# A change to a kernel

A Trainium2 kernel in raw Bass. Each change is traced through the code before it is run; then its result is given, and at the end why.

## The inputs

The reference program's inputs, by name, type and shape:

~~~text
x: float32 [4, 512, 512]
ctx_1024: float32 [4, 512, 256]
g_xattn: float32 [2]
g_ffn: float32 [2]
L0_xattn_in_proj_w: float32 [512, 256]
L0_xattn_conv_w: float32 [512, 1, 4]
L0_xattn_conv_b: float32 [512]
L0_xattn_x_proj_w: float32 [48, 512]
L0_xattn_dt_proj_w: float32 [512, 16]
L0_xattn_dt_proj_b: float32 [512]
L0_xattn_A_log: float32 [512, 16]
L0_xattn_D: float32 [512]
L0_ffn_w1: float32 [2048, 512]
L0_ffn_w2: float32 [512, 2048]
L1_xattn_Wq: float32 [128, 256]
L1_xattn_bq: float32 [128]
L1_xattn_Wk: float32 [128, 256]
L1_xattn_bk: float32 [128]
L1_ffn_proj1: float32 [2048, 512]
L1_ffn_proj1_bias: float32 [2048]
L1_ffn_proj2: float32 [512, 2048]
L1_ffn_proj2_bias: float32 [512]
L1_ffn_gate_w: float32 [512, 8]
~~~

## The kernel

This version passes the check below. Parts that the changes do not touch are left out, as marked.

~~~python
from contextlib import ExitStack
import numpy as np
import concourse.bass as bass
from concourse import mybir
F32 = mybir.dt.float32
BF16 = mybir.dt.bfloat16
ALU = mybir.AluOpType
ACT = mybir.ActivationFunctionType
AX = mybir.AxisListType
P = 128
B = 4
L = 512
D = 512
C = 256
FF = 2048
NS = 16
R = 16
TAPS = 4
T = L // P
J = D // P
KC = C // P
FT = FF // P
FC = FF // 512
HALF = 2
W = HALF * L
HN = NS * (J // HALF)
SCANBUFS = 3
DECAYBUFS = 3
RING = 4
PAD = TAPS - 1
LN_EPS = 1e-5
Q_EPS = 1e-5
MAGIC = 1.5 * 2.0 ** 23
SLOTS = 15
PC_CONVW, PC_CONVB, PC_DTB, PC_D, PC_ALOG = 0, TAPS, TAPS + 1, TAPS + 2, TAPS + 3
PC_N = TAPS + 3 + NS
SCAN_SLOTS = {4: (0, None), 5: (1, 2), 6: (3, 4), 7: (5, 6), 8: (7, 8), 9: (9, 10), 10: (11, 12), 11: (13, 14), 12: (15, None)}
QK_SLOT = 5
ATT_SLOTS = {6: 0, 7: 1, 8: 2, 9: 3}
ATT_LAST_SLOT = 10
ZSTAT_SLOT = 10
ZS_SLOT = 12
GATE_SLOT = 13
QUANT_SLOT = 14
DT_BANKS = (0, 1, 5, 6)
FFN_UP = {5: (None, 0), **{6 + i: (2 * i + 1, 2 * i + 2) for i in range(FT // 2 - 1)}, 13: (FT - 1, None)}
FFN_DOWN = {6: (0, None), **{7 + i: (2 * i + 1, 2 * i + 2) for i in range(FT // 2 - 1)}, 14: (None, FT - 1)}
def state_at(slot, which):
    return SCAN_SLOTS[slot][which] if slot in SCAN_SLOTS else None
class Tally:
    def __init__(self, sem, per):
        self.sem, self.per, self.n = sem, per, 0
    def start(self):
        assert self.n in (0, self.per), (self.n, self.per)
        self.n = 0
    def link(self, eng, b, ins):
        self.n += 1
        ins.then_inc(self.sem, 1)
        eng.wait_ge(self.sem, b * self.per + self.n)
def program(nc, x_d, ctxT_d, ipw_d, xpw_d, dtw_d, pch_d, w1_d, w2_d, wqk_d, bqk_d, ffn_d, b1_d, b2_d, gate_d,
            ident_d, identb_d, pick_d, out_d):
    with ExitStack() as ctx:
        def sb(name, shape, dt=F32):
            return ctx.enter_context(nc.sbuf_tensor(name, shape, dt))
        def sem(name):
            return ctx.enter_context(nc.semaphore(name))
        banks = [ctx.enter_context(nc.psum_tensor(f"bank{i}", [P, 512], F32)) for i in range(8)]
        ident = sb("ident", [P, P])
        identb = sb("identb", [P, P], BF16)
        pick = sb("pick", [P, 2 * NS], BF16)
        ones = sb("ones", [P, P])
        expo = sb("expo", [P, 2])
        ipw = sb("ipw", [P, KC, D])
        xpw = sb("xpw", [P, J, P])
        dtw = sb("dtw", [R, D])
        pch = sb("pch", [P, J, PC_N])
        a_neg = sb("a_neg", [P, J, NS])
# ... lines 78 to 80 left out
        b2 = sb("b2", [P, D])
        gates = sb("gates", [P, 4])
        w1q = sb("w1q", [P, J, FF], BF16)
        w2q = sb("w2q", [P, FT, D], BF16)
        wsum = sb("wsum", [P, 2])
        wstat = sb("wstat", [P, 2, 4])
        ring = sb("ring", [P, RING, 2 * D])
        ctxT = sb("ctxT", [P, KC, L])
# ... lines 89 to 94 left out
        work = sb("work", [P, SCANBUFS, HALF, L])
# ... lines 96 to 108 left out
        stage = sb("stage", [P, 4 * FF])
# ... lines 110 to 117 left out
        zs = (xn, qk)
        fst = sb("fst", [P, T, 24])
        bf_bank = [banks[i][:, :].bitcast(BF16) for i in range(8)]
        s_const = sem("s_const")
        s_stage = sem("s_stage")
        s_ctx = sem("s_ctx")
        s_x = sem("s_x")
# ... lines 125 to 127 left out
        s_ones = sem("s_ones")
        s_aneg = sem("s_aneg")
        s_gates = sem("s_gates")
        s_b2 = sem("s_b2")
        s_wsq = sem("s_wsq")
        s_wmean = sem("s_wmean")
        s_wms = sem("s_wms")
        s_wstat = sem("s_wstat")
        s_wscaled = sem("s_wscaled")
        s_wq = sem("s_wq")
        s_pad = sem("s_pad")
        s_inproj = sem("s_inproj")
        s_inprojc = sem("s_inprojc")
# ... lines 141 to 160 left out
        s_scan = sem("s_scan")
        s_hc = sem("s_hc")
        s_acc = sem("s_acc")
        s_qkmm = sem("s_qkmm")
        s_qk = sem("s_qk")
        s_emm = sem("s_emm")
        s_emax = sem("s_emax")
# ... lines 168 to 174 left out
        s_y = sem("s_y")
# ... lines 176 to 209 left out
        pool_f = Tally(sem("pool_f"), 2 * T)
        dve_w = Tally(sem("dve_w"), 0)
        consts = (
            (ipw[:], ipw_d.rearrange("(k p) e -> p k e", p=P)),
            (pch[:], pch_d.rearrange("(j p) c -> p j c", p=P)),
            (xpw[:], xpw_d.rearrange("(k p) e -> p k e", p=P)),
            (gates[:], gate_d), (dtw[:], dtw_d), (pick[:], pick_d), (ident[:], ident_d), (identb[:], identb_d),
            (bqk[:], bqk_d), (b1[:], b1_d), (b2[:], b2_d),
            (wqk[:, :, 0, :], wqk_d[0].rearrange("(k p) e -> p k e", p=P)),
            (wqk[:, :, 1, :], wqk_d[1].rearrange("(k p) e -> p k e", p=P)),
        )
        const_wait = len(consts) * 16
        carried = {e: sem(f"s_carried_{e}") for e in ("dve", "pool")}
        def carry_wait(eng, name):
            eng.sem_inc(carried[name], 1)
        block = ctx.enter_context(nc.Block())
        @block.sync
        def _(sp):
            def load_ring(slot, f):
                sp.dma_start(ring[:, slot, :], ffn_d[f]).then_inc(s_ring[slot], 16)
            sp.dma_start(ctxT[:], ctxT_d[0].rearrange("(k p) l -> p k l", p=P)).then_inc(s_ctx, 16)
            for dst, src in consts:
                sp.dma_start(dst, src).then_inc(s_const, 16)
            sp.dma_start(xres[:], x_d[0].rearrange("(t p) d -> p t d", p=P)).then_inc(s_x, 16)
            sp.dma_start(stage[:].rearrange("p (k f) -> p k f", k=J),
# ... lines 235 to 240 left out
            def load_context(b):
                sp.wait_ge(s_qkmm, (b - 1) * 2 + 2)
                sp.dma_start(ctxT[:], ctxT_d[b].rearrange("(k p) l -> p k l", p=P)).then_inc(s_ctx, 16)
# ... lines 244 to 266 left out
        def _(pe):
# ... lines 268 to 275 left out
            def bcast_next(b, slot, which, i):
                n = state_at(slot, which)
                if n is not None and n + 1 < NS:
                    scan_bcast(b, n + 1, i)
            def att_transpose(b, j):
                pe.wait_ge(s_eprob, b * J + j + 1)
                for k in range(J):
                    last = pe.transpose(banks[1][:, k * P:(k + 1) * P], ex[:, k * P:(k + 1) * P], ident[:])
                last.then_inc(s_eT, 1)
# ... lines 285 to 332 left out
            def q_transposes(b, ts):
                for t in ts:
                    pe.wait_ge(s_q1, b * T + t + 1)
                    if t:
                        pe.wait_ge(s_qT, b * T + t)
                    else:
                        pe.wait_ge(s_x1, b * T + T - 1)
                    for k in range(J):
                        last = pe.transpose(bf_bank[1][:, k * P:(k + 1) * P], q1[:, t % 2, k * P:(k + 1) * P], identb[:])
                    last.then_inc(s_q1T, 1)
# ... lines 343 to 422 left out
                                     start=f == 0, stop=f == FT - 1)
                last.then_inc(s_fmm2, 1)
            def middle(b, m, prev, scans, rest):
                if rest:
                    up1(b, 3, range(FC - 1))
                    down1(b, 1)
                    up1(b, 3, (FC - 1,))
                    norm_transpose(b, 0)
                    transpose_h(b, 2)
                if scans:
                    low_rank(m)
                if rest:
                    down1(b, 2)
                    norm_transpose(b, 1)
                    transpose_h(b, 3)
                if scans:
                    step_sizes(m, prev)
                if rest:
                    attend(b, 0)
                    down1(b, 3)
                if scans:
                    scan_bcast(m, 0, 0)
                if rest:
                    norm_transpose(b, 2)
                    attend(b, 1)
                if scans:
                    scan_bcast(m, 0, 1)
                if rest:
                    norm_transpose(b, 3)
                    attend(b, 2)
            def pass_(b, scans, rest=True):
                m, prev = (b + 1, b) if rest else (0, None)
                for slot in range(SLOTS):
# ... lines 456 to 502 left out
                        if slot == 5:
                            norm_transpose(b, 7)
                        f_up(b, ups[1])
                    if scans:
                        bcast_next(m, slot, 1, 0)
                        if slot == GATE_SLOT:
                            gate_transposes(m, (2, 3))
# ... lines 510 to 514 left out
                            q_transposes(m, (0, 1))
                    if rest:
                        f_down(b, downs[1])
                    if scans and slot == QUANT_SLOT:
                        q_transposes(m, (2, 3))
            def weights(slot):
                if slot == 4:
                    weight_mean(0)
                if slot == 9:
                    weight_mean(1)
            def weight_mean(i):
                pe.wait_ge(s_wsq, i + 1)
                pe.matmul(banks[3][:, i:i + 1], ones[:], wsum[:, i:i + 1], start=True, stop=True).then_inc(s_wmean, 1)
            pe.wait_ge(s_const, const_wait)
            pe.wait_ge(s_ones, 2)
            pass_(None, True, rest=False)
            pe.wait_ge(s_wq, 8)
            with pe.Fori(0, B - 1) as i:
# ... lines 533 to 535 left out
        def _(act):
# ... lines 537 to 607 left out
                    act.wait_ge(s_dbuP, prev * NS + NS)
                copy_bc(b, 0, i)
            def middle(b, m, prev, scans, rest):
                if rest:
                    gelu1(b, 3)
                    norm_copy(b, 0)
                    h_copy(b, 2)
                if scans:
                    low_rank_copy(m, prev)
                if rest:
                    norm_copy(b, 1)
                    h_copy(b, 3)
                if scans:
                    softplus(m, prev)
                    first_copy(m, prev, 0)
                if rest:
                    norm_copy(b, 2)
                if scans:
                    first_copy(m, prev, 1)
                if rest:
                    norm_copy(b, 3)
# ... lines 629 to 685 left out
            def pass_(b, scans, rest=True):
                m, prev = (b + 1, b) if rest else (0, None)
                for slot in range(SLOTS):
# ... lines 689 to 718 left out
                    if rest:
                        if slot < 2:
                            h_copy(b, slot)
                    else:
                        weights(slot)
                    if scans:
                        if slot == 1:
# ... lines 726 to 745 left out
                        if slot == QUANT_SLOT:
                            q_copy(m, range(T))
            def weights(slot):
                if slot == 4:
                    square(0, w1q[:].rearrange("p a b -> p (a b)"))
                if 5 <= slot < 7:
                    quantise(0, 2 * (slot - 5))
                    quantise(0, 2 * (slot - 5) + 1)
                if slot == 9:
                    square(1, w2q[:].rearrange("p a b -> p (a b)"))
                if 10 <= slot < 14:
                    quantise(1, slot - 10)
            act.wait_ge(s_const, const_wait)
            act.activation(gates[:], gates[:], ACT.Tanh).then_inc(s_gates, 1)
            act.activation(a_neg[:], pch[:, :, PC_ALOG:], ACT.Exp).then_inc(s_aneg, 1)
            act.wait_ge(s_aneg, 1)
            act.activation(a_neg[:], a_neg[:], ACT.Copy, scale=-1.0).then_inc(s_aneg, 1)
            act.wait_ge(s_aneg, 2)
            act.wait_ge(s_gates, 1)
            def square(i, junk):
                act.wait_ge(s_stage, 16 * (i + 1))
                act.activation(junk, stage[:], ACT.Square, accum_out=wsum[:, i:i + 1]).then_inc(s_wsq, 1)
                act.wait_ge(s_wsq, i + 1)
            def quantise(i, c):
                dst = (w1q if i == 0 else w2q)[:].rearrange("p a b -> p (a b)")
                act.wait_ge(s_wscaled, 4 * i + c + 1)
                act.activation(dst[:, c * FF:(c + 1) * FF], stage[:, c * FF:(c + 1) * FF], ACT.Copy,
                               bias=-MAGIC).then_inc(s_wq, 1)
            pass_(None, True, rest=False)
            with act.Fori(0, B - 1) as i:
                pass_(i, True)
            pass_(B - 1, False)
        @block.vector
        def _(dve):
            def half_step(b, n, p):
                s = 2 * n + p
                js = slice(p * HALF, (p + 1) * HALF)
                w3 = work[:, s % SCANBUFS, :, :]
                flat = w3.rearrange("p a l -> p (a l)")
                if p == 0:
                    dve.wait_ge(s_bcc, b * 2 * NS + 2 * n + 1)
                    if s >= SCANBUFS:
                        dve.wait_ge(s_acc, b * HN + s - SCANBUFS + 1)
                    dve.tensor_tensor(w3, du[:, js, :], bcast[:, n % 2, :].unsqueeze(1).broadcast_to([P, HALF, L]),
                                      ALU.mult).then_inc(s_dbu, 1)
                    dve.wait_ge(s_dbu, b * NS + n + 1)
                else:
                    dve.wait_ge(s_dbuP, b * NS + n + 1)
                dve.wait_ge(s_decay, b * HN + s + 1)
                dve.tensor_tensor_scan(flat, decay[:, s % DECAYBUFS, :, :].rearrange("p a l -> p (a l)"), flat, 0.0,
                                       ALU.mult, ALU.add).then_inc(s_scan, 1)
                dve.wait_ge(s_scan, b * HN + s + 1)
                dve.wait_ge(s_bcc, b * 2 * NS + 2 * n + 2)
                dve.tensor_tensor(w3, w3, ccast[:, n % 2, :].unsqueeze(1).broadcast_to([P, HALF, L]),
                                  ALU.mult).then_inc(s_hc, 1)
            def convolve(b, j):
                if j == 0:
                    dve_p.start()
                dve.wait_ge(s_inprojc, b * J + j + 1)
                for k in range(TAPS - 1):
                    ins = dve.scalar_tensor_tensor(u[:, j, :], xpad[:, j % 2, k:k + L], pch[:, j, k:k + 1],
                                                   u[:, j, :], ALU.mult, ALU.add)
                    if k < TAPS - 2:
                        dve_p.link(dve, b, ins)
                    else:
                        ins.then_inc(s_conv, 1)
# ... lines 812 to 833 left out
                dve.wait_ge(s_dt, b * 2 + p + 1)
                dve.tensor_tensor(du[:, js, :], dt[:, js, :], u[:, js, :], ALU.mult).then_inc(s_du, 1)
            def middle(b, m, scans, rest):
                if rest:
                    h_scale(b, 2)
                    norm_apply(b, 0)
                    h_quant(b, 2)
                    second(b, 1)
                    h_scale(b, 3)
                if scans:
                    split(m)
                if rest:
                    norm_apply(b, 1)
                    h_quant(b, 3)
                    second(b, 2)
                if scans:
                    softplus_max(m)
                if rest:
                    norm_apply(b, 2)
                if scans:
                    softplus_tmp(m)
                if rest:
                    second(b, 3)
                    third(b, 0)
                if scans:
                    softplus_sum(m, 0)
                if rest:
                    norm_apply(b, 3)
                if scans:
                    softplus_sum(m, 1)
            def half(b, slot, which, p):
                if state_at(slot, which) is not None:
                    half_step(b, state_at(slot, which), p)
            def energy_max(b, slot):
                if slot in ATT_SLOTS:
                    j = ATT_SLOTS[slot]
                    dve.wait_ge(s_emm, b * J + j + 1)
                    dve.tensor_reduce(ast[:, j, 0:1], banks[1][:], AX.X, ALU.max, negate=True).then_inc(s_emax, 1)
            def mixer_last(b, prev, slot):
                if slot == ZSTAT_SLOT:
                    dve.wait_ge(s_x, b * 16 + 16)
                    for j in range(J):
                        dve_m.link(dve, b, dve.bn_stats(zst[:, j, 0:6], xres[:, j, :]))
                        carry_wait(dve, "dve")
                        dve.bn_aggr(zst[:, j, 6:8], zst[:, j, 0:6]).then_inc(s_zst, 1)
                if slot in ATT_SLOTS:
                    att_probs(b, slot)
                if slot == GATE_SLOT:
                    for p in range(2):
                        js = slice(p * HALF, (p + 1) * HALF)
                        dve.wait_ge(s_zs, b * J + (p + 1) * HALF)
                        dve.wait_ge(s_acc, b * HN + HN - 1 + p)
                        dve.tensor_tensor(u[:, js, :], u[:, js, :], zs[p][:, :, :], ALU.mult).then_inc(s_y, 1)
                    for t in range(T):
                        first_sum(b, t)
                        if t == T - 2:
                            quantise(b, 0)
                if slot == QUANT_SLOT:
                    for t in range(1, T):
                        quantise(b, t)
# ... lines 894 to 901 left out
            def quantise(b, t):
                st = mst[:, t, :]
                dve.wait_ge(s_x1rs, b * T + t + 1)
                if t:
                    dve.wait_ge(s_q1, b * T + t)
                dve_m.link(dve, b, dve.tensor_scalar(x1n, xres[:, t, :], st[:, 6:7], st[:, 9:10],
                                                     ALU.subtract, ALU.mult))
                dve_m.link(dve, b, dve.tensor_reduce(st[:, 10:11], x1n, AX.X, ALU.max, apply_absolute_value=True))
                dve_m.link(dve, b, dve.tensor_scalar(st[:, 11:12], st[:, 10:11], Q_EPS, 1.0 / 127.0,
                                                     ALU.max, ALU.mult))
                dve_m.link(dve, b, dve.reciprocal(st[:, 12:13], st[:, 11:12]))
                dve.tensor_scalar(st[:, 13:14], st[:, 11:12], wstat[:, 0, 2:3], None, ALU.mult)
                dve_m.link(dve, b, dve.tensor_scalar(x1n, x1n, st[:, 12:13], MAGIC, ALU.mult, ALU.add))
                if t >= 2:
                    dve.wait_ge(s_q1T, b * T + t - 1)
                dve.tensor_scalar(q1[:, t % 2, :], x1n, MAGIC, 127.0, ALU.subtract, ALU.min).then_inc(s_q1, 1)
# ... lines 918 to 922 left out
            def norm(b, i):
                t = i % T
                st = fst[:, t, 8:18]
                dve_f.link(dve, b, dve.bn_stats(st[:, 0:6], xb[:, t, :]))
                carry_wait(dve, "dve")
                dve.bn_aggr(st[:, 6:8], st[:, 0:6]).then_inc(s_lnst, 1)
            def norm_apply(b, i):
                t = i % T
                st = fst[:, t, 8:18]
                dve.wait_ge(s_lnrs, b * 2 * T + i + 1)
                if i >= 2:
                    dve.wait_ge(s_xnT, b * 2 * T + i - 1)
                dve.tensor_scalar(xn[:, i % 2, :], xb[:, t, :], st[:, 6:7], st[:, 9:10],
                                  ALU.subtract, ALU.mult).then_inc(s_xn, 1)
            def h_scale(b, t):
                st = fst[:, t, :]
                dve.wait_ge(s_gelu, b * T * FC + (t + 1) * FC)
                dve_f.link(dve, b, dve.tensor_reduce(st[:, 0:1], h[t % 2], AX.X, ALU.max, apply_absolute_value=True))
                dve_f.link(dve, b, dve.tensor_scalar(st[:, 1:2], st[:, 0:1], Q_EPS, 1.0 / 127.0, ALU.max, ALU.mult))
                dve.reciprocal(st[:, 2:3], st[:, 1:2]).then_inc(s_hsc, 1)
            def h_quant(b, t):
                dve.wait_ge(s_hr, b * T + t + 1)
                if t:
                    dve.wait_ge(s_hqT, b * 2 * T + 2 * t)
                dve.tensor_scalar(hq[:], h[t % 2], MAGIC, 127.0, ALU.subtract, ALU.min).then_inc(s_hq, 1)
# ... lines 948 to 971 left out
            dve.sem_inc(s_x4, 1)
            dve.memset(decay[:, :, :, 0:1], 0.0).then_inc(s_pad, 1)
            dve.wait_ge(s_pad, 2)
            dve.wait_ge(s_const, const_wait)
            dve.wait_ge(s_gates, 1)
            dve.tensor_scalar(b2[:], b2[:], gates[:, 3:4], None, ALU.mult).then_inc(s_b2, 1)
            def weight_scale(i, c):
                w = stage[:, c * FF:(c + 1) * FF]
                dve.wait_ge(s_wstat, i + 1)
                dve_w.link(dve, 0, dve.tensor_scalar(w, w, wstat[:, i, 1:2], 1.0, ALU.mult, ALU.min))
                dve.tensor_scalar(w, w, -1.0, MAGIC, ALU.max, ALU.add).then_inc(s_wscaled, 1)
            def weight_mean(i):
                dve.wait_ge(s_wmean, i + 1)
                dve.tensor_scalar(wstat[:, i, 0:1], banks[3][:, i:i + 1], 1.0 / (FF * D), Q_EPS,
                                  ALU.mult, ALU.max).then_inc(s_wms, 1)
            def weights(slot):
                if slot == 4:
                    weight_mean(0)
                if 5 <= slot < 7:
                    weight_scale(0, 2 * (slot - 5))
                    weight_scale(0, 2 * (slot - 5) + 1)
                if slot == 9:
                    weight_mean(1)
                if 10 <= slot < 14:
                    weight_scale(1, slot - 10)
            def pass_(b, scans, rest=True):
                m, prev = (b + 1, b) if rest else (0, None)
                if rest:
                    dve_f.start()
                if scans:
                    dve_m.start()
                for slot in range(SLOTS):
                    if slot == 3:
                        middle(b, m, scans, rest)
                    if rest:
                        if slot < 2:
                            h_scale(b, slot)
                        if slot == 4:
                            third(b, 1)
                            norm_apply(b, 4)
                        if slot == 5:
                            norm_apply(b, 6)
                    if scans:
                        if slot == 0:
                            convolve(m, 0)
                        if slot == 1:
                            convolve(m, 2)
                        half(m, slot, 0, 0)
                    if rest:
                        if slot < 2:
                            h_quant(b, slot)
                        if slot == 1:
                            second(b, 0)
                        if slot == 4:
                            third(b, 2)
                            third(b, 3)
                    else:
                        weights(slot)
                    if scans:
                        if slot == 0:
                            convolve(m, 1)
                        if slot == 1:
                            convolve(m, 3)
                        half(m, slot, 0, 1)
                        energy_max(m, slot)
                    if rest:
                        if slot == 4:
                            norm_apply(b, 5)
                        if slot == 5:
                            norm_apply(b, 7)
                    if scans:
                        half(m, slot, 1, 0)
                        half(m, slot, 1, 1)
                        mixer_last(m, prev, slot)
                    if rest and slot == SLOTS - 1:
                        fourth(b)
# ... lines 1048 to 1052 left out
        def _(pool):
            def softplus_log(b):
                for p in range(2):
                    pool.wait_ge(s_sptmp, b * 2 + p + 1)
                    pool.tensor_tensor(sptmp[p], work[:, p, :, :], sptmp[p], ALU.subtract).then_inc(s_log, 1)
            def start_sum(b):
                for j in range(J):
                    if j % HALF == 0:
                        pool.wait_ge(s_du, b * 2 + j // HALF + 1)
                    carry_wait(pool, "pool")
                    pool.tensor_scalar(u[:, j, :], u[:, j, :], pch[:, j, PC_D:PC_D + 1], 1.0,
                                       ALU.mult, ALU.mult).then_inc(s_accin, 1)
                pool.wait_ge(s_accin, b * J + J)
                state_input(b, 0)
            def middle(b, m, scans, rest):
                if rest:
                    h_round(b, 2)
                    norm(b, 1)
                    h_round(b, 3)
                    norm(b, 2)
                if scans:
                    softplus_log(m)
                if rest:
                    norm(b, 3)
                    norm(b, 4)
                if scans:
                    start_sum(m)
            def rsqrt(tally, b, tmp, var, eps, out, last=None):
                carry_wait(pool, "pool")
                tally.link(pool, b, pool.tensor_scalar(tmp, var, eps, 1.0, ALU.add, ALU.mult))
                ins = pool.tensor_tensor(out, tmp, expo[:, 0:1], ALU.pow)
                if last is None:
                    tally.link(pool, b, ins)
                else:
                    ins.then_inc(last, 1)
            def state_input(b, n):
                s = 2 * n + 1
                pool.wait_ge(s_bcc, b * 2 * NS + 2 * n + 1)
                if s >= SCANBUFS:
                    pool.wait_ge(s_acc, b * HN + s - SCANBUFS + 1)
                pool.tensor_tensor(work[:, s % SCANBUFS, :, :], du[:, HALF:, :],
                                   bcast[:, n % 2, :].unsqueeze(1).broadcast_to([P, HALF, L]), ALU.mult)\
                    .then_inc(s_dbuP, 1)
            def accumulate(b, n, p):
                s = 2 * n + p
                js = slice(p * HALF, (p + 1) * HALF)
                pool.wait_ge(s_hc, b * HN + s + 1)
                if s >= 2:
                    pool.wait_ge(s_acc, b * HN + s - 1)
                pool.tensor_tensor(u[:, js, :], u[:, js, :], work[:, s % SCANBUFS, :, :], ALU.add).then_inc(s_acc, 1)
            def half(b, slot, which, p):
                n = state_at(slot, which)
                if n is not None:
                    accumulate(b, n, p)
                    if p == 0 and n + 1 < NS:
                        state_input(b, n + 1)
            def mixer_last(b, slot):
                if slot == ZSTAT_SLOT:
                    for j in range(J):
                        st = zst[:, j, :]
                        pool.wait_ge(s_zst, b * J + j + 1)
                        rsqrt(pool_m, b, st[:, 8:9], st[:, 7:8], LN_EPS, st[:, 9:10])
                        carry_wait(pool, "pool")
                        pool.tensor_scalar(st[:, 10:11], st[:, 6:7], st[:, 9:10], -1.0, ALU.mult,
                                           ALU.mult).then_inc(s_zrs, 1)
                if slot == GATE_SLOT:
                    for t in range(T):
                        st = mst[:, t, :]
                        pool.wait_ge(s_x1st, b * T + t + 1)
                        rsqrt(pool_m, b, st[:, 8:9], st[:, 7:8], LN_EPS, st[:, 9:10], s_x1rs)
            def norm(b, i):
                st = fst[:, i % T, 8:18]
                pool.wait_ge(s_lnst, b * 2 * T + i + 1)
                rsqrt(pool_f, b, st[:, 8:9], st[:, 7:8], LN_EPS, st[:, 9:10], s_lnrs)
            def h_round(b, t):
                pool.wait_ge(s_hsc, b * T + t + 1)
                carry_wait(pool, "pool")
                pool.tensor_scalar(h[t % 2], h[t % 2], fst[:, t, 2:3], MAGIC, ALU.mult, ALU.add).then_inc(s_hr, 1)
            def bias(b, t):
                pool.wait_ge(s_xn, b * 2 * T + T + t + 1)
                if t == 0:
                    pool.wait_ge(s_b2, 1)
                pool.tensor_tensor(xb[:, t, :], xb[:, t, :], b2[:], ALU.add).then_inc(s_x3b, 1)
            pool.memset(expo[:, 0:1], -0.5).then_inc(pool_s.sem, 1)
            pool.memset(expo[:, 1:2], 0.5).then_inc(s_ones, 1)
            pool.wait_ge(pool_s.sem, 1)
            pool.wait_ge(s_ones, 2)
            pool_s.n = 1
            pool.wait_ge(s_const, const_wait)
            def weight_rms(i):
                st = wstat[:, i, :]
                pool.wait_ge(s_wms, i + 1)
                pool_s.link(pool, 0, pool.tensor_tensor(st[:, 1:2], st[:, 0:1], expo[:, 0:1], ALU.pow))
                pool_s.link(pool, 0, pool.tensor_tensor(st[:, 2:3], st[:, 0:1], expo[:, 1:2], ALU.pow))
                if i == 0:
                    pool.sem_inc(s_wstat, 1)
                else:
                    pool.wait_ge(s_gates, 1)
                    carry_wait(pool, "pool")
                    pool.tensor_scalar(st[:, 3:4], st[:, 2:3], 1.0, gates[:, 2:3], ALU.mult, ALU.mult)\
                        .then_inc(s_wstat, 1)
            def weights(slot):
                if slot == 4:
                    weight_rms(0)
                if slot == 9:
                    weight_rms(1)
            def pass_(b, scans, rest=True):
                m = b + 1 if rest else 0
                if rest:
                    pool_f.start()
                if scans:
                    pool_m.start()
                for slot in range(SLOTS):
                    if slot == 3:
                        middle(b, m, scans, rest)
                    if rest:
                        if slot < 2:
                            h_round(b, slot)
                        if slot == 4:
                            norm(b, 5)
                        if slot == 5:
                            bias(b, 2)
                    else:
                        weights(slot)
                    if scans:
                        half(m, slot, 0, 0)
                    if rest:
                        if slot == 1:
                            norm(b, 0)
                        if slot == 4:
                            norm(b, 6)
                            norm(b, 7)
                            bias(b, 0)
                        if slot == 5:
                            bias(b, 3)
                    if scans:
                        half(m, slot, 0, 1)
                    if rest:
                        if slot == 4:
                            bias(b, 1)
                    if scans:
                        half(m, slot, 1, 0)
                        half(m, slot, 1, 1)
                        mixer_last(m, slot)
            pass_(None, True, rest=False)
            with pool.Fori(0, B - 1) as i:
                pass_(i, True)
            pass_(B - 1, False)
def kernel(x, ctx_1024, g_xattn, g_ffn, L0_xattn_in_proj_w, L0_xattn_conv_w, L0_xattn_conv_b, L0_xattn_x_proj_w,
# ... lines 1202 to 1209 left out
    rank, rest = xp[:R].T, xp[R:].T
# ... lines 1211 to 1239 left out
    args = [nc.dram_tensor(name, a.shape, mybir.dt.from_np(a.dtype), kind="ExternalInput").ap()
            for name, a in arrays.items()]
    out = nc.dram_tensor("out_dram", (B, L, D), F32, kind="ExternalOutput").ap()
# ... lines 1243 to 1246 left out
~~~

## The check

Each version is built for the chip and then run in the instruction-level simulator with its race detector on. The run must end, and the outputs must be finite and agree with the reference within bounds. A version can fail by a data race, a semaphore race, a deadlock, NaN or inf, wrong values, a read of memory that it has not written, or a refusal by the build. The simulator fills memory that was never written with NaN and refuses most reads of bytes that still belong to an earlier tile.

## Change 1, to the kernel above

~~~diff
--- before.py
+++ after.py
@@ -42,6 +42,9 @@
 ZS_SLOT = 12
 GATE_SLOT = 13
 QUANT_SLOT = 14
+WEIGHT_SLOTS = (({3: (0, 1), 4: (2,), 5: (3,)}, {6: (0, 1), 7: (2, 3)}),
+                ({9: (0, 1), 10: (2, 3)}, {11: (0, 1), 12: (2, 3)}))
+SUM_BANKS = (4, 5)
 DT_BANKS = (0, 1, 5, 6)
 FFN_UP = {5: (None, 0), **{6 + i: (2 * i + 1, 2 * i + 2) for i in range(FT // 2 - 1)}, 13: (FT - 1, None)}
 FFN_DOWN = {6: (0, None), **{7 + i: (2 * i + 1, 2 * i + 2) for i in range(FT // 2 - 1)}, 14: (None, FT - 1)}
@@ -69,7 +72,7 @@
         identb = sb("identb", [P, P], BF16)
         pick = sb("pick", [P, 2 * NS], BF16)
         ones = sb("ones", [P, P])
-        expo = sb("expo", [P, 2])
+        expo = sb("expo", [P, 3])
         ipw = sb("ipw", [P, KC, D])
         xpw = sb("xpw", [P, J, P])
         dtw = sb("dtw", [R, D])
@@ -82,7 +85,7 @@
         gates = sb("gates", [P, 4])
         w1q = sb("w1q", [P, J, FF], BF16)
         w2q = sb("w2q", [P, FT, D], BF16)
-        wsum = sb("wsum", [P, 2])
+        wsum = sb("wsum", [P, 2, 4])
         wstat = sb("wstat", [P, 2, 4])
         ring = sb("ring", [P, RING, 2 * D])
         ctxT = sb("ctxT", [P, KC, L])
@@ -118,6 +121,7 @@
         zs = (xn, qk)
         fst = sb("fst", [P, T, 24])
         bf_bank = [banks[i][:, :].bitcast(BF16) for i in range(8)]
+        s_first = sem("s_first")
         s_const = sem("s_const")
         s_stage = sem("s_stage")
         s_ctx = sem("s_ctx")
@@ -134,6 +138,7 @@
         s_wms = sem("s_wms")
         s_wstat = sem("s_wstat")
         s_wscaled = sem("s_wscaled")
+        s_wclip = sem("s_wclip")
         s_wq = sem("s_wq")
         s_pad = sem("s_pad")
         s_inproj = sem("s_inproj")
@@ -161,6 +166,7 @@
         s_scan = sem("s_scan")
         s_hc = sem("s_hc")
         s_acc = sem("s_acc")
+        s_sum = sem("s_sum")
         s_qkmm = sem("s_qkmm")
         s_qk = sem("s_qk")
         s_emm = sem("s_emm")
@@ -210,8 +216,6 @@
         pool_f = Tally(sem("pool_f"), 2 * T)
         dve_w = Tally(sem("dve_w"), 0)
         consts = (
-            (ipw[:], ipw_d.rearrange("(k p) e -> p k e", p=P)),
-            (pch[:], pch_d.rearrange("(j p) c -> p j c", p=P)),
             (xpw[:], xpw_d.rearrange("(k p) e -> p k e", p=P)),
             (gates[:], gate_d), (dtw[:], dtw_d), (pick[:], pick_d), (ident[:], ident_d), (identb[:], identb_d),
             (bqk[:], bqk_d), (b1[:], b1_d), (b2[:], b2_d),
@@ -219,6 +223,11 @@
             (wqk[:, :, 1, :], wqk_d[1].rearrange("(k p) e -> p k e", p=P)),
         )
         const_wait = len(consts) * 16
+        first_consts = (
+            (ipw[:], ipw_d.rearrange("(k p) e -> p k e", p=P)),
+            (pch[:], pch_d.rearrange("(j p) c -> p j c", p=P)),
+        )
+        first_wait = len(first_consts) * 16
         carried = {e: sem(f"s_carried_{e}") for e in ("dve", "pool")}
         def carry_wait(eng, name):
             eng.sem_inc(carried[name], 1)
@@ -228,6 +237,8 @@
             def load_ring(slot, f):
                 sp.dma_start(ring[:, slot, :], ffn_d[f]).then_inc(s_ring[slot], 16)
             sp.dma_start(ctxT[:], ctxT_d[0].rearrange("(k p) l -> p k l", p=P)).then_inc(s_ctx, 16)
+            for dst, src in first_consts:
+                sp.dma_start(dst, src).then_inc(s_first, 16)
             for dst, src in consts:
                 sp.dma_start(dst, src).then_inc(s_const, 16)
             sp.dma_start(xres[:], x_d[0].rearrange("(t p) d -> p t d", p=P)).then_inc(s_x, 16)
@@ -277,6 +288,14 @@
                 n = state_at(slot, which)
                 if n is not None and n + 1 < NS:
                     scan_bcast(b, n + 1, i)
+            def sum_half(slot, which):
+                n = state_at(slot, which)
+                if n is not None:
+                    pe.wait_ge(s_hc, 2 * n + 2)
+                    for q in range(HALF):
+                        last = pe.matmul(banks[SUM_BANKS[q]][:], ident[:], work[:, (2 * n + 1) % SCANBUFS, q, :],
+                                         start=n == 0, stop=n == NS - 1)
+                    last.then_inc(s_sum, 1)
             def att_transpose(b, j):
                 pe.wait_ge(s_eprob, b * J + j + 1)
                 for k in range(J):
@@ -423,6 +442,9 @@
                                      start=f == 0, stop=f == FT - 1)
                 last.then_inc(s_fmm2, 1)
             def middle(b, m, prev, scans, rest):
+                if not rest:
+                    pe.wait_ge(s_const, const_wait)
+                    pe.wait_ge(s_ones, 2)
                 if rest:
                     up1(b, 3, range(FC - 1))
                     down1(b, 1)
@@ -503,6 +525,8 @@
                         if slot == 5:
                             norm_transpose(b, 7)
                         f_up(b, ups[1])
+                    else:
+                        sum_half(slot, 0)
                     if scans:
                         bcast_next(m, slot, 1, 0)
                         if slot == GATE_SLOT:
@@ -515,18 +539,21 @@
                             q_transposes(m, (0, 1))
                     if rest:
                         f_down(b, downs[1])
+                    else:
+                        sum_half(slot, 1)
                     if scans and slot == QUANT_SLOT:
                         q_transposes(m, (2, 3))
             def weights(slot):
-                if slot == 4:
+                if slot == 5:
                     weight_mean(0)
-                if slot == 9:
+                if slot == 10:
                     weight_mean(1)
             def weight_mean(i):
-                pe.wait_ge(s_wsq, i + 1)
-                pe.matmul(banks[3][:, i:i + 1], ones[:], wsum[:, i:i + 1], start=True, stop=True).then_inc(s_wmean, 1)
-            pe.wait_ge(s_const, const_wait)
-            pe.wait_ge(s_ones, 2)
+                pe.wait_ge(s_wsq, 4 * i + 4)
+                for c in range(4):
+                    last = pe.matmul(banks[3][:, i:i + 1], ones[:], wsum[:, i, c:c + 1], start=c == 0, stop=c == 3)
+                last.then_inc(s_wmean, 1)
+            pe.wait_ge(s_first, first_wait)
             pass_(None, True, rest=False)
             pe.wait_ge(s_wq, 8)
             with pe.Fori(0, B - 1) as i:
@@ -608,6 +635,9 @@
                     act.wait_ge(s_dbuP, prev * NS + NS)
                 copy_bc(b, 0, i)
             def middle(b, m, prev, scans, rest):
+                if not rest:
+                    set_up()
+                    weights(3)
                 if rest:
                     gelu1(b, 3)
                     norm_copy(b, 0)
@@ -719,7 +749,7 @@
                     if rest:
                         if slot < 2:
                             h_copy(b, slot)
-                    else:
+                    elif slot != 3:
                         weights(slot)
                     if scans:
                         if slot == 1:
@@ -746,45 +776,54 @@
                         if slot == QUANT_SLOT:
                             q_copy(m, range(T))
             def weights(slot):
-                if slot == 4:
-                    square(0, w1q[:].rearrange("p a b -> p (a b)"))
-                if 5 <= slot < 7:
-                    quantise(0, 2 * (slot - 5))
-                    quantise(0, 2 * (slot - 5) + 1)
-                if slot == 9:
-                    square(1, w2q[:].rearrange("p a b -> p (a b)"))
-                if 10 <= slot < 14:
-                    quantise(1, slot - 10)
-            act.wait_ge(s_const, const_wait)
-            act.activation(gates[:], gates[:], ACT.Tanh).then_inc(s_gates, 1)
-            act.activation(a_neg[:], pch[:, :, PC_ALOG:], ACT.Exp).then_inc(s_aneg, 1)
-            act.wait_ge(s_aneg, 1)
-            act.activation(a_neg[:], a_neg[:], ACT.Copy, scale=-1.0).then_inc(s_aneg, 1)
-            act.wait_ge(s_aneg, 2)
-            act.wait_ge(s_gates, 1)
-            def square(i, junk):
+                for i, (squares, rounds) in enumerate(WEIGHT_SLOTS):
+                    if slot in squares:
+                        square(i, squares[slot])
+                    if slot in rounds:
+                        for c in rounds[slot]:
+                            scale(i, c)
+                        for c in rounds[slot]:
+                            quantise(i, c)
+            def set_up():
+                act.wait_ge(s_const, const_wait)
+                act.activation(gates[:], gates[:], ACT.Tanh).then_inc(s_gates, 1)
+                act.activation(a_neg[:], pch[:, :, PC_ALOG:], ACT.Exp).then_inc(s_aneg, 1)
+                act.wait_ge(s_aneg, 1)
+                act.activation(a_neg[:], a_neg[:], ACT.Copy, scale=-1.0).then_inc(s_aneg, 1)
+                act.wait_ge(s_aneg, 2)
+                act.wait_ge(s_gates, 1)
+            def square(i, cs):
+                junk = (w1q if i == 0 else w2q)[:].rearrange("p a b -> p (a b)")
                 act.wait_ge(s_stage, 16 * (i + 1))
-                act.activation(junk, stage[:], ACT.Square, accum_out=wsum[:, i:i + 1]).then_inc(s_wsq, 1)
-                act.wait_ge(s_wsq, i + 1)
+                for c in cs:
+                    act.activation(junk[:, c * FF:(c + 1) * FF], stage[:, c * FF:(c + 1) * FF], ACT.Square,
+                                   accum_out=wsum[:, i, c:c + 1]).then_inc(s_wsq, 1)
+            def scale(i, c):
+                w = stage[:, c * FF:(c + 1) * FF]
+                act.wait_ge(s_wstat, i + 1)
+                act.activation(w, w, ACT.Identity, scale=wstat[:, i, 1:2], bias=expo[:, 2:3]).then_inc(s_wscaled, 1)
             def quantise(i, c):
                 dst = (w1q if i == 0 else w2q)[:].rearrange("p a b -> p (a b)")
-                act.wait_ge(s_wscaled, 4 * i + c + 1)
+                act.wait_ge(s_wclip, 4 * i + c + 1)
                 act.activation(dst[:, c * FF:(c + 1) * FF], stage[:, c * FF:(c + 1) * FF], ACT.Copy,
                                bias=-MAGIC).then_inc(s_wq, 1)
+            act.wait_ge(s_first, first_wait)
             pass_(None, True, rest=False)
             with act.Fori(0, B - 1) as i:
                 pass_(i, True)
             pass_(B - 1, False)
         @block.vector
         def _(dve):
-            def half_step(b, n, p):
+            def half_step(b, prev, n, p):
                 s = 2 * n + p
                 js = slice(p * HALF, (p + 1) * HALF)
                 w3 = work[:, s % SCANBUFS, :, :]
                 flat = w3.rearrange("p a l -> p (a l)")
                 if p == 0:
                     dve.wait_ge(s_bcc, b * 2 * NS + 2 * n + 1)
-                    if s >= SCANBUFS:
+                    if s >= SCANBUFS and prev is None:
+                        dve.wait_ge(s_sum, (s - SCANBUFS + 1) // 2)
+                    elif s >= SCANBUFS:
                         dve.wait_ge(s_acc, b * HN + s - SCANBUFS + 1)
                     dve.tensor_tensor(w3, du[:, js, :], bcast[:, n % 2, :].unsqueeze(1).broadcast_to([P, HALF, L]),
                                       ALU.mult).then_inc(s_dbu, 1)
@@ -834,6 +873,8 @@
                 dve.wait_ge(s_dt, b * 2 + p + 1)
                 dve.tensor_tensor(du[:, js, :], dt[:, js, :], u[:, js, :], ALU.mult).then_inc(s_du, 1)
             def middle(b, m, scans, rest):
+                if not rest:
+                    gate_bias()
                 if rest:
                     h_scale(b, 2)
                     norm_apply(b, 0)
@@ -861,9 +902,9 @@
                     norm_apply(b, 3)
                 if scans:
                     softplus_sum(m, 1)
-            def half(b, slot, which, p):
+            def half(b, prev, slot, which, p):
                 if state_at(slot, which) is not None:
-                    half_step(b, state_at(slot, which), p)
+                    half_step(b, prev, state_at(slot, which), p)
             def energy_max(b, slot):
                 if slot in ATT_SLOTS:
                     j = ATT_SLOTS[slot]
@@ -882,7 +923,11 @@
                     for p in range(2):
                         js = slice(p * HALF, (p + 1) * HALF)
                         dve.wait_ge(s_zs, b * J + (p + 1) * HALF)
-                        dve.wait_ge(s_acc, b * HN + HN - 1 + p)
+                        dve.wait_ge(s_acc, HN if prev is None else b * HN + HN - 1 + p)
+                        if prev is None and p:
+                            for q in range(HALF):
+                                dve_w.link(dve, 0, dve.tensor_tensor(u[:, HALF + q, :], u[:, HALF + q, :],
+                                                                     banks[SUM_BANKS[q]][:], ALU.add))
                         dve.tensor_tensor(u[:, js, :], u[:, js, :], zs[p][:, :, :], ALU.mult).then_inc(s_y, 1)
                     for t in range(T):
                         first_sum(b, t)
@@ -972,28 +1017,27 @@
             dve.sem_inc(s_x4, 1)
             dve.memset(decay[:, :, :, 0:1], 0.0).then_inc(s_pad, 1)
             dve.wait_ge(s_pad, 2)
-            dve.wait_ge(s_const, const_wait)
-            dve.wait_ge(s_gates, 1)
-            dve.tensor_scalar(b2[:], b2[:], gates[:, 3:4], None, ALU.mult).then_inc(s_b2, 1)
-            def weight_scale(i, c):
+            dve.wait_ge(s_first, first_wait)
+            def gate_bias():
+                dve.wait_ge(s_const, const_wait)
+                dve.wait_ge(s_gates, 1)
+                dve.tensor_scalar(b2[:], b2[:], gates[:, 3:4], None, ALU.mult).then_inc(s_b2, 1)
+            def weight_clip(i, c):
                 w = stage[:, c * FF:(c + 1) * FF]
-                dve.wait_ge(s_wstat, i + 1)
-                dve_w.link(dve, 0, dve.tensor_scalar(w, w, wstat[:, i, 1:2], 1.0, ALU.mult, ALU.min))
-                dve.tensor_scalar(w, w, -1.0, MAGIC, ALU.max, ALU.add).then_inc(s_wscaled, 1)
+                dve.wait_ge(s_wscaled, 4 * i + c + 1)
+                dve.tensor_scalar(w, w, MAGIC - 1.0, MAGIC + 1.0, ALU.max, ALU.min).then_inc(s_wclip, 1)
             def weight_mean(i):
                 dve.wait_ge(s_wmean, i + 1)
                 dve.tensor_scalar(wstat[:, i, 0:1], banks[3][:, i:i + 1], 1.0 / (FF * D), Q_EPS,
                                   ALU.mult, ALU.max).then_inc(s_wms, 1)
             def weights(slot):
-                if slot == 4:
+                if slot == 5:
                     weight_mean(0)
-                if 5 <= slot < 7:
-                    weight_scale(0, 2 * (slot - 5))
-                    weight_scale(0, 2 * (slot - 5) + 1)
-                if slot == 9:
+                if slot == 10:
                     weight_mean(1)
-                if 10 <= slot < 14:
-                    weight_scale(1, slot - 10)
+                for i, (squares, rounds) in enumerate(WEIGHT_SLOTS):
+                    for c in rounds.get(slot, ()):
+                        weight_clip(i, c)
             def pass_(b, scans, rest=True):
                 m, prev = (b + 1, b) if rest else (0, None)
                 if rest:
@@ -1016,7 +1060,7 @@
                             convolve(m, 0)
                         if slot == 1:
                             convolve(m, 2)
-                        half(m, slot, 0, 0)
+                        half(m, prev, slot, 0, 0)
                     if rest:
                         if slot < 2:
                             h_quant(b, slot)
@@ -1032,7 +1076,7 @@
                             convolve(m, 1)
                         if slot == 1:
                             convolve(m, 3)
-                        half(m, slot, 0, 1)
+                        half(m, prev, slot, 0, 1)
                         energy_max(m, slot)
                     if rest:
                         if slot == 4:
@@ -1040,8 +1084,8 @@
                         if slot == 5:
                             norm_apply(b, 7)
                     if scans:
-                        half(m, slot, 1, 0)
-                        half(m, slot, 1, 1)
+                        half(m, prev, slot, 1, 0)
+                        half(m, prev, slot, 1, 1)
                         mixer_last(m, prev, slot)
                     if rest and slot == SLOTS - 1:
                         fourth(b)
@@ -1055,7 +1099,7 @@
                 for p in range(2):
                     pool.wait_ge(s_sptmp, b * 2 + p + 1)
                     pool.tensor_tensor(sptmp[p], work[:, p, :, :], sptmp[p], ALU.subtract).then_inc(s_log, 1)
-            def start_sum(b):
+            def start_sum(b, prev):
                 for j in range(J):
                     if j % HALF == 0:
                         pool.wait_ge(s_du, b * 2 + j // HALF + 1)
@@ -1063,8 +1107,8 @@
                     pool.tensor_scalar(u[:, j, :], u[:, j, :], pch[:, j, PC_D:PC_D + 1], 1.0,
                                        ALU.mult, ALU.mult).then_inc(s_accin, 1)
                 pool.wait_ge(s_accin, b * J + J)
-                state_input(b, 0)
-            def middle(b, m, scans, rest):
+                state_input(b, prev, 0)
+            def middle(b, m, prev, scans, rest):
                 if rest:
                     h_round(b, 2)
                     norm(b, 1)
@@ -1076,7 +1120,7 @@
                     norm(b, 3)
                     norm(b, 4)
                 if scans:
-                    start_sum(m)
+                    start_sum(m, prev)
             def rsqrt(tally, b, tmp, var, eps, out, last=None):
                 carry_wait(pool, "pool")
                 tally.link(pool, b, pool.tensor_scalar(tmp, var, eps, 1.0, ALU.add, ALU.mult))
@@ -1085,27 +1129,32 @@
                     tally.link(pool, b, ins)
                 else:
                     ins.then_inc(last, 1)
-            def state_input(b, n):
+            def state_input(b, prev, n):
                 s = 2 * n + 1
                 pool.wait_ge(s_bcc, b * 2 * NS + 2 * n + 1)
                 if s >= SCANBUFS:
-                    pool.wait_ge(s_acc, b * HN + s - SCANBUFS + 1)
+                    pool.wait_ge(s_acc, n if prev is None else b * HN + s - SCANBUFS + 1)
                 pool.tensor_tensor(work[:, s % SCANBUFS, :, :], du[:, HALF:, :],
                                    bcast[:, n % 2, :].unsqueeze(1).broadcast_to([P, HALF, L]), ALU.mult)\
                     .then_inc(s_dbuP, 1)
-            def accumulate(b, n, p):
+            def accumulate(b, prev, n, p):
                 s = 2 * n + p
                 js = slice(p * HALF, (p + 1) * HALF)
+                if prev is None and p:
+                    if n == NS - 1:
+                        pool.wait_ge(s_sum, NS)
+                        pool.sem_inc(s_acc, NS)
+                    return
                 pool.wait_ge(s_hc, b * HN + s + 1)
-                if s >= 2:
-                    pool.wait_ge(s_acc, b * HN + s - 1)
+                if n:
+                    pool.wait_ge(s_acc, n if prev is None else b * HN + s - 1)
                 pool.tensor_tensor(u[:, js, :], u[:, js, :], work[:, s % SCANBUFS, :, :], ALU.add).then_inc(s_acc, 1)
-            def half(b, slot, which, p):
+            def half(b, prev, slot, which, p):
                 n = state_at(slot, which)
                 if n is not None:
-                    accumulate(b, n, p)
+                    accumulate(b, prev, n, p)
                     if p == 0 and n + 1 < NS:
-                        state_input(b, n + 1)
+                        state_input(b, prev, n + 1)
             def mixer_last(b, slot):
                 if slot == ZSTAT_SLOT:
                     for j in range(J):
@@ -1134,6 +1183,7 @@
                     pool.wait_ge(s_b2, 1)
                 pool.tensor_tensor(xb[:, t, :], xb[:, t, :], b2[:], ALU.add).then_inc(s_x3b, 1)
             pool.memset(expo[:, 0:1], -0.5).then_inc(pool_s.sem, 1)
+            pool.memset(expo[:, 2:3], MAGIC)
             pool.memset(expo[:, 1:2], 0.5).then_inc(s_ones, 1)
             pool.wait_ge(pool_s.sem, 1)
             pool.wait_ge(s_ones, 2)
@@ -1152,19 +1202,19 @@
                     pool.tensor_scalar(st[:, 3:4], st[:, 2:3], 1.0, gates[:, 2:3], ALU.mult, ALU.mult)\
                         .then_inc(s_wstat, 1)
             def weights(slot):
-                if slot == 4:
+                if slot == 5:
                     weight_rms(0)
-                if slot == 9:
+                if slot == 10:
                     weight_rms(1)
             def pass_(b, scans, rest=True):
-                m = b + 1 if rest else 0
+                m, prev = (b + 1, b) if rest else (0, None)
                 if rest:
                     pool_f.start()
                 if scans:
                     pool_m.start()
                 for slot in range(SLOTS):
                     if slot == 3:
-                        middle(b, m, scans, rest)
+                        middle(b, m, prev, scans, rest)
                     if rest:
                         if slot < 2:
                             h_round(b, slot)
@@ -1175,7 +1225,7 @@
                     else:
                         weights(slot)
                     if scans:
-                        half(m, slot, 0, 0)
+                        half(m, prev, slot, 0, 0)
                     if rest:
                         if slot == 1:
                             norm(b, 0)
@@ -1186,13 +1236,13 @@
                         if slot == 5:
                             bias(b, 3)
                     if scans:
-                        half(m, slot, 0, 1)
+                        half(m, prev, slot, 0, 1)
                     if rest:
                         if slot == 4:
                             bias(b, 1)
                     if scans:
-                        half(m, slot, 1, 0)
-                        half(m, slot, 1, 1)
+                        half(m, prev, slot, 1, 0)
+                        half(m, prev, slot, 1, 1)
                         mixer_last(m, slot)
             pass_(None, True, rest=False)
             with pool.Fori(0, B - 1) as i:
~~~

### Trace

1. Hunks in order.
- Constants: `WEIGHT_SLOTS`, `SUM_BANKS = (4, 5)`.
- `expo` grows to [P,3], `wsum` to [P,2,4]; new semaphores `s_first`, `s_wclip`, `s_sum`.
- `ipw` and `pch` loads move to `s_first` (wait 32).
- PE: `sum_half` reads `work`, accumulates into banks 4 and 5, increments `s_sum`; the `s_const` and `s_ones` waits move to slot 3; `weight_mean` becomes four matmuls at slots 5 and 10.
- ACT: `set_up` moves to slot 3; `square` is chunked and loses its wait on `s_wsq`; new `scale`; `quantise` waits on `s_wclip`.
- DVE: first-pass wait on `s_sum`; PSUM sums added at `GATE_SLOT`; `gate_bias`; `weight_clip` replaces `weight_scale`.
- Pool: first-pass `s_acc` counts; odd steps skipped; memset of `expo[:, 2:3]`; `weight_rms` at slots 5 and 10.

2. Writers of `work` in the first pass (`prev is None`, b=0). Step s = 2n+p uses buffer s % 3, last used by step s-3.
Even s: DVE writes it. Step s-3 is odd and is now read by PE. For s=4 the wait is `s_sum >= (4-3+1)//2 = 1`. Step 1 is n=0, whose `sum_half` gives `s_sum` = 1. For s=30 the wait is 14; step 27 is n=13, giving 14. The skill's tensor page states matmuls complete in program order, so `last.then_inc` covers both q. Closed by that wait.
Odd s: Pool `state_input(n)` writes it, s-3 = 2(n-1), read by Pool `accumulate(n-1, 0)`. Only even steps increment `s_acc`, so that add gives n. `wait_ge(s_acc, n)` matches: n=1 waits 1, n=15 waits 15. That add itself waited `s_hc >= s-2`, so DVE's work on the buffer had ended too.

3. PE read. `pe.wait_ge(s_hc, 2 * n + 2)`: step 2n+1 is increment number 2n+2; n=0 waits 2, n=15 waits 32. Operands are fp32 SBUF, output [128,512] fp32 fills one bank. `start=n == 0` at slot 4, `stop` at slot 12. `ident` is covered by the `s_const` wait in `middle` at slot 3. Correct.

4. `s_acc` totals. Sixteen adds give 16; `pool.sem_inc(s_acc, NS)` gives 32 = HN, so batch 1 starts at the old base. Is the sequencer increment ordered after the sixteenth add? The Trainium skill, PSUM page, says a sequencer-only instruction waits for dispatch of earlier instructions, not their completion. At n=15: `accumulate(15,0)` waits `s_acc >= 15`, issues the add with `.then_inc(s_acc, 1)`; `state_input` is skipped as n+1 = NS; `accumulate(15,1)` runs `wait_ge(s_sum, NS)` then `sem_inc(s_acc, NS)`. `s_sum` = 16 follows from `s_hc >= 32`, a DVE and PE chain. DVE step 31 waits on `s_dbuP` 16, `s_decay`, `s_scan`, `s_bcc`; none follows the last add. So the semaphore goes 15→16→32 or 15→31→32. The two increments are unordered.
Which waits lie between 16 and 31? Pool's first-pass waits reach 15 at most. DVE's gate wait is HN = 32, which needs both increments in either order. Batch 1 waits begin at 32+s-3+1 ≥ 33. No printed wait falls in the ambiguous range, so no printed wait passes early. Left-out functions might wait on `s_acc`; with `prev * HN + HN` forms they also need the full 32, but those lines are not printed.

5. DVE gate. `s_acc >= 32` implies the `sem_inc`, issued after `s_sum >= 16`, so banks 4 and 5 are complete, and all adds to `u[:, 0:2]` are done. `u[:, 2:4]` was last written by `start_sum`, followed by `pool.wait_ge(s_accin, ...)`, earlier on Pool. Each add has one PSUM input and is linked: `dve_w` counts 1, 2, being its only remaining user. The multiply follows the link.

6. Other users of banks 4 and 5 from slot 4 to the gate. `DT_BANKS = (0, 1, 5, 6)` puts a step-size result in bank 5 in `middle`. Does its evacuation precede `sum_half(n=0)`? `s_hc >= 2` follows step 1, which waits `s_dbuP` 1, after `s_du` 2, after `s_dt` 2, the end of the softplus chain fed from those banks. The reads are in left-out softplus code, but the printed chain passes through `dt`. The banks of `scan_bcast`, `qk_products`, `energies`, `gate_transposes` are left out. The later overwrite of banks 4/5: next-pass work; `s_y` 2 and `s_q1` follow the linked adds on DVE, and `q_transposes` waits `s_q1` before the next pass begins.

7. Weights chain, i=0. ACT squares chunks 0,1 at slot 3, 2 at slot 4, 3 at slot 5: `s_wsq` = 4. PE waits 4, DVE `s_wmean` 1, Pool `s_wms` 1, `s_wstat` 1. For i=1: `s_wsq` 8 at slot 10. Removed wait `act.wait_ge(s_wsq, i + 1)`: it ordered the junk write and `stage` read before later writes. Now `scale` waits `s_wstat`, which descends from all four squares, and `quantise` waits `s_wclip`, after `scale`. Square 1 reading the refilled `stage` waits `s_stage` 32; the reload's wait is left out and unchanged, and `s_wq` still counts 4 then 8. Counts `4*i+c+1` match the order c = 0..3.
Cycle test, slot 6: DVE runs `half(6,0,0)` then clip waiting `s_wscaled` 1; ACT's `scale` needs only slot-5 work. ACT's `quantise` waits on DVE, whose preceding step n=3, p=0 needs `s_bcc` 7 and `s_decay` 7 from ACT and `s_sum` 2 from PE (slot 5). If ACT produces decay 7 after `weights(6)` there is a cycle, but the old `quantise` in slot 6 already waited on DVE's `weight_scale`, placed after that same step, so ACT produces both earlier. Slot 12: step 30 likewise, as the old code quantised at 12. Slot 5: PE's `weight_mean(0)` waits on ACT's slot-5 square; DVE waits for it after step 2 and before step 3; `sum_half(5,0)` needs step 3. Where PE calls `weights` is left out; `sum_half(slot, 0)` sits after it in the printed order only if that call is in the omitted upper part.

8. `expo[:, 2:3]`. `pool.memset(expo[:, 2:3], MAGIC)` carries no increment. Its reader is ACT `scale`, waiting `s_wstat` 1. That descends from the next memset's `s_ones` increment, awaited by `pool.wait_ge(s_ones, 2)`, and from linked Pool instructions. The Trainium skill, TensorE page, calls GPSIMD strict FIFO per Q7 core; each core writes its own 16 partitions in both memsets, and completion needs all eight cores. So the later completion covers the earlier write per core. Whether the detector credits this is not stated.

9. Values. Old: round(clip(w·s, ±1)); new: clip(round(w·s)) through MAGIC±1, both exact in fp32. Rounding is monotone and fixes ±1, so results agree. ACT's single rounding changes only near-ties. Summation order of `u[:, 2:4]` changes by fp32 rounding only.

10. Deferred constants. Slots 0–2 now have only `ipw`, `pch`, `ctxT`. `convolve` reads `pch`, covered by `s_first`. `a_neg`, `gates` are made at slot 3 before `low_rank_copy`; Pool still waits `s_const` at start. Pool's `pch` read in `start_sum` follows `s_du` from DVE, which waited `s_first`. Both semaphores are awaited at full count. Slot 0–2 bodies of PE and ACT are left out.

11. Weighing. No printed line gives a certain fault. Ranked risks: the unordered `sem_inc(s_acc, NS)` against the last add, harmless for printed waits since 32 needs both; the unsignalled memset, closed by `pool.wait_ge(s_ones, 2)` under per-core FIFO; unseen users of banks 4/5. The riskiest new access is DVE's read of the sum banks, closed by `pool.wait_ge(s_sum, NS)` and `dve.wait_ge(s_acc, HN ...)`. The forecast is a pass, with a data race the likeliest alternative.

Verdict before the run: it passes the check (chance of passing: 57 in 100).

### Result

The version passed the check.

## Why change 1 passed

A near version failed with a data race:

~~~text
RaceCondition: Single-core race (core 0)
READ(u) without proper synchronization with prior op WRITE(u) which is Pool instruction #62, but this READ is only synchronized with Pool instructions through #61.
Prior Instruction I-4587 :  PL TensorTensor wait:S[s_acc]>=15 out=[dt.float32@u_set:[[2048, 128], [1, 1024]]] in=[dt.float32@u_set:[[2048, 128], [1, 1024]], dt.float32@work_set:[[3072, 128], [1, 1024]]] op=AluOpType.add  update:S[s_acc]++1
Current Instruction I-3342 : DVE TensorTensor wait:S[s_acc]>=31 out=[dt.float32@u_set:[[2048, 128], [1, 1024]]] in=[dt.float32@u_set:[[2048, 128], [1, 1024]], dt.float32@xn_set:[[1024, 128], [1, 1024]]] op=AluOpType.mult  update:S[s_y]++1
~~~

From that version to this one (the hunks that bear on the fault; 13 others are left out):

~~~diff
--- before.py
+++ after.py
@@ -913,5 +924,5 @@
                         js = slice(p * HALF, (p + 1) * HALF)
                         dve.wait_ge(s_zs, b * J + (p + 1) * HALF)
-                        dve.wait_ge(s_acc, b * HN + HN - 1 + p)
+                        dve.wait_ge(s_acc, HN if prev is None else b * HN + HN - 1 + p)
                         if prev is None and p:
                             for q in range(HALF):
~~~

The weakest place is the first-pass count of `s_acc`. Pool adds only the even steps, sixteen increments of 1, and `pool.sem_inc(s_acc, NS)` then brings the total to HN = 32. That increment waits on `s_sum` reaching 16, not on the last add. The Trainium skill's PSUM page gives the rule: a sequencer-only instruction waits for earlier instructions to be dispatched, not completed. So `s_acc` can go from 15 to 31 while the add for n = 15 is still writing `u[:, 0:2]`.

The near version kept `b * HN + HN - 1 + p`, which is 31 for b = 0, p = 0. Its message names the pair. I-4587 is the Pool add with `wait:S[s_acc]>=15`, the last one. I-3342 is the DVE gate multiply of `u` by `xn`, which is `zs[0]`, with `wait:S[s_acc]>=31`. Message and page agree.

The same expression stands in the passing kernel. There every add incremented by 1 and no `sem_inc` touched `s_acc` in the printed code, so 31 was the increment of step 30's own add.

This version waits for `HN if prev is None`. The value 32 needs 15 + 1 + 16, both increments in either order. It also implies `pool.wait_ge(s_sum, NS)`, so banks 4 and 5 are complete before DVE reads them.

The trace in hindsight. Steps 4 and 5 decided it: they found the orders 15→16→32 and 15→31→32 and showed that the gate wait of 32 needs both increments. The near version's wait of 31 falls in that gap.

Steps 6, 7 and 10 rested on left-out lines, as did "its only remaining user" in step 5. The cycle test in step 7 argued from the old kernel's order. The pass settles, for the simulator, those doubts: other users of banks 4 and 5, the slot 5 and 6 cycles, left-out waits on `s_acc`, and the unsignalled `expo[:, 2:3]` memset. That memset's ordering on the chip is not run.

To carry over. When a change skips some increments of a counting semaphore and makes up the total with one `sem_inc`, list the values the semaphore can take in either order against the last engine-attached increment. Unless a wait or an explicit drain orders the `sem_inc` after that last increment, every later wait that is to cover it, unchanged ones included, must ask for a count that only both increments reach.
